# A change to a kernel

A Trainium2 kernel in Tile. Each change is traced through the code before it is run; then its result is given, and at the end why.

## The inputs

From the reference program:

~~~python
kernel_name = 'mk_decoder_preln_d1_seqx_r4_0e5453'
~~~

The reference program's inputs, by name, type and shape:

~~~text
x: float32 [8, 512, 256]
ctx_1024: float32 [8, 512, 256]
L0_attn_W_A: float32 [16, 256]
L0_attn_W_V: float32 [256, 256]
L0_attn_W_O: float32 [256, 256]
L0_attn_b_O: float32 [256]
L0_xattn_WK: float32 [256, 256]
L0_xattn_WV: float32 [256, 256]
L0_xattn_WQ: float32 [256, 256]
L0_ffn_router_w: float32 [256, 16]
L0_ffn_wg_r: float32 [16, 256, 64]
L0_ffn_wu_r: float32 [16, 256, 64]
L0_ffn_wd_r: float32 [16, 64, 256]
L0_ffn_wg_s: float32 [2, 256, 128]
L0_ffn_wu_s: float32 [2, 256, 128]
L0_ffn_wd_s: float32 [2, 128, 256]
~~~

## The kernel

This version passes the check below.

~~~python
from contextlib import ExitStack, nullcontext
import concourse.bass as bass
import concourse.tile as tile
from concourse import mybir
from concourse._compat import with_exitstack
from concourse.masks import make_causal_mask, make_identity
F32 = mybir.dt.float32
I32 = mybir.dt.int32
AF = mybir.ActivationFunctionType
ALU = mybir.AluOpType
AX = mybir.AxisListType
PSUM = bass.MemoryType.PSUM
DRAM = bass.MemoryType.DRAM
P = 128
B, S, D = 8, 512, 256
NT = S // P
KC = D // P
H, HD = 16, 16
NE = 16
MR = 64
NRT = NE * MR // P
NMT = NRT + 2
NSH = 2
GROUPS = ((0, 1, 2, 3, 4, 5, 6), (7,))
MIXED = 5
STAY = (4, 5, 6, 7)
XW = D + 2
FAR = float(1 << 16)
QT = 4
def n_tiles(g):
    n = (len(GROUPS[g]) * S * 2 + NE * (P - 1)) // P
    return -(-n // QT) * QT
EPS = 1e-5
ZW = P + S
HPT = 4
MASKED = -1e30
def merged(*lists):
    at = [((i + 0.5) / len(x), n, i) for n, x in enumerate(lists) for i in range(len(x))]
    return [lists[n][i] for _, n, i in sorted(at)]
def idle(n):
    return [lambda: None] * n
def named(names, steps):
    names = names.split()
    assert len(names) == len(steps)
    return dict(zip(names, steps))
BACK = "c00 c01 s0 c10 c11 s1 p0 p1 t20 sc0 sc1 t21 pt0 sc2 pt1 at0 sc3 at1 pt2 at2 pt3 t30 at3 t31 lg rt rk sd0 sd1 sd2 sd3 sd4 sd5 sd6 sd7"
FRONT = "tr0 tr1 z v0 v1 q0 q1 cv0 cv1 bias"
ORDER = """
c00 c01 s0 c10 c11 s1 +tr0 +tr1 -rk +v0 -h0 p0 p1 -sd0 -sd1 -sd2 +v1 -h1 t20 -sd3 -sd4 -sd5 -sd6 -sd7 +z sc0 sc1 t21 +q0 pt0 sc2 pt1
at0 sc3 at1 ++l0 pt2 +q1 at2 pt3 -d0 t30 at3 ++l1 +cv0 +cv1 +bias t31 lg -d1 rt
"""
ORDER6 = """
c00 c01 s0 c10 c11 s1 +tr0 +tr1 -rk +v0 p0 p1 -sd0 -sd1 -sd2 +v1 t20 -sd3 -sd4 -sd5 -sd6 -sd7 +z sc0 sc1 t21 +q0 pt0 sc2 pt1
at0 sc3 at1 pt2 +q1 at2 pt3 t30 at3 +cv0 +cv1 +bias t31 lg rt
"""
ORDER7 = """
--h0 c00 c01 --h1 -rk s0 c10 c11 s1 --d0 -sd0 -sd1 p0 p1 -sd2 -sd3 -sd4 -sd5 --d1 tab t20 -sd6 -sd7 -h0 sc0 sc1 tab1 t21 -h1 f0 f1 f2 pick pt0 sc2 pt1 -d0 at0 sc3 -d1 turn | at1 k0 k1 k2 k3 pt2 at2 pt3 t30 at3 t31 lg rt
"""
@with_exitstack
def decoder_layer(ctx: ExitStack, tc: tile.TileContext, x, ctxT, waT, wvT, woT, bo, wkT, xwv, wqT, wr, wg, wu, wd, out):
    nc = tc.nc
    const = ctx.enter_context(tc.tile_pool(name="const", bufs=1))
    sb = ctx.enter_context(tc.tile_pool(name="sb", bufs=2))
    small = ctx.enter_context(tc.tile_pool(name="small", bufs=4))
    dram = ctx.enter_context(tc.tile_pool(name="dram", bufs=2, space=DRAM))
    ps = ctx.enter_context(tc.tile_pool(name="ps", bufs=2, space=PSUM))
    st = [dict() for _ in range(B)]
    def load_x(b):
        st[b]["x"] = sb.tile([P, NT, D], F32, tag="x", bufs=4, name=f"x{b}")
        nc.sync.dma_start(out=st[b]["x"], in_=x[b].rearrange("(c p) d -> p c d", p=P))
    def load_ctx(b):
        st[b]["ctxT"] = sb.tile([P, KC, S], F32, tag="ctxT", bufs=1, name=f"ctxT{b}")
        nc.sync.dma_start(out=st[b]["ctxT"], in_=ctxT[b])
    load_x(0)
    ones = const.tile([P, P], F32, name="ones")
    nc.vector.memset(ones, 1.0)
    idle_p = ps.tile([P, 512], F32, tag="mm", bufs=3, name="idle_p")
    for i in range(14):
        nc.tensor.matmul(idle_p[:, :P], ones, ones, start=True, stop=True)
    ident = const.tile([P, P], F32, name="ident")
    make_identity(nc, ident)
    mask = const.tile([P, P], F32, name="mask")
    make_causal_mask(nc, mask, MASKED)
    power = const.tile([P, NT], F32, name="power")
    nc.gpsimd.memset(power, -0.5)
    rank_i = sb.tile([P, NT, NE], I32, tag="h", bufs=3, name="rank_i")
    nc.gpsimd.iota(rank_i, pattern=[[0, NT], [-1, NE]], base=NE, channel_multiplier=0)
    rank = const.tile([P, NT, NE], F32, name="rank")
    nc.vector.tensor_copy(rank, rank_i)
    before = const.tile([P, P], F32, name="before")
    nc.gpsimd.affine_select(out=before, in_=ones, compare_op=ALU.is_gt, fill=0.0, base=0, pattern=[[1, P]], channel_multiplier=-1)
    def counted(name, shape, pattern, channel):
        i = sb.tile(shape, I32, tag="h", bufs=3, name=f"{name}_i")
        nc.gpsimd.iota(i, pattern=pattern, base=0, channel_multiplier=channel)
        f = const.tile(shape, F32, name=name)
        nc.vector.tensor_copy(f, i)
        return f
    tok = counted("tok", [P, max(len(g) for g in GROUPS) * NT], [[S, max(len(g) for g in GROUPS)], [1, NT]], NT)
    expert_no = counted("expert_no", [P, NE], [[1, NE]], 0)
    def load(name, src, shape, tag=None):
        t = sb.tile(shape, F32, tag=tag, name=name) if tag else const.tile(shape, F32, name=name)
        nc.sync.dma_start(out=t, in_=src)
        return t
    wv_sb = const.tile([P, KC, D + H], F32, name="wv_sb")
    wa_sb = wv_sb[:, :, D:]
    nc.sync.dma_start(out=wa_sb, in_=waT)
    nc.sync.dma_start(out=wv_sb[:, :, :D], in_=wvT)
    wq_sb = load("wq_sb", wqT, [P, KC, D], "qT")
    wk_sb = load("wk_sb", wkT, [P, KC, D], "v2")
    load_ctx(0)
    xwv_sb = load("xwv_sb", xwv, [P, KC, D])
    load_x(1)
    wo_sb = load("wo_sb", woT, [P, KC, D])
    bo_sb = load("bo_sb", bo.partition_broadcast(P), [P, 1, D])
    wr_sb = const.tile([P, KC, 32], F32, name="wr_sb")
    nc.gpsimd.memset(wr_sb, 0.0)
    nc.sync.dma_start(out=wr_sb[:, :, :NE], in_=wr)
    wg_sb = load("wg_sb", wg[:, :, NRT * P:], [P, KC, NSH * P])
    wu_sb = load("wu_sb", wu[:, :, NRT * P:], [P, KC, NSH * P])
    wd_sb = load("wd_sb", wd[:, NRT:, :], [P, NSH, D])
    wgu_r = const.tile([P, 2, KC, NE * MR], F32, name="wgu_r")
    wdn_d = dram.tile([NE * MR, D], F32, tag="wdn_d", bufs=1, name="wdn_d")
    def load_experts():
        last = st[0]["T_ins"]
        for n, w in enumerate((wg, wu)):
            with tc.issue_after(last):
                last = nc.sync.dma_start(out=wgu_r[:, n], in_=w[:, :, :NE * MR]).ins
        for o in range(2):
            with tc.issue_after(last):
                last = nc.sync.dma_start(out=wdn_d.rearrange("(t o m) d -> o t m d", o=2, m=MR)[o], in_=wd[o * MR:(o + 1) * MR, :NRT, :].rearrange("m t d -> t m d")).ins
    blank = dram.tile([P, XW], F32, tag="blank", bufs=1, name="blank")
    def load_blank():
        t = sb.tile([P, XW], F32, tag="pr", bufs=2, name="blank_sb")
        nc.gpsimd.memset(t, 0.0)
        nc.gpsimd.memset(t[:, 0:1], FAR)
        nc.sync.dma_start(out=blank, in_=t)
    def put_blanks(g, e, behind):
        xg, n, m = grp[g]["xg"], grp[g]["n"], NE // 4 + (e == 3)
        with tc.issue_after(behind):
            ins = nc.sync.dma_start(
                out=bass.AP(xg.tensor, xg.offset + e * (NE // 4) * (n + P) * XW, [[(n + P) * XW, m], [XW, P], [1, XW]]),
                in_=bass.AP(blank.tensor, blank.offset, [[0, m], [XW, P], [1, XW]]),
            ).ins
        tc.declare_no_dep(ins, group=f"send{g}", reason="rows of different places")
        tc.add_to_no_dep_group(f"send{g}", ins)
    grp = []
    for g, bs in enumerate(GROUPS):
        n = len(bs) * S
        first = const.tile([P, NE], F32, name=f"first{g}")
        nc.vector.tensor_scalar(first, expert_no, float(n + P), float(P), ALU.mult, ALU.add)
        xg = dram.tile([NE * (n + P) + P, XW], F32, tag=f"xg{g}", bufs=1, name=f"xg{g}")
        grp.append({
            "g": g, "n": n, "first": first, "xg": xg,
            "yg": dram.tile([2 * n, D], F32, tag=f"yg{g}", bufs=1, name=f"yg{g}"),
        })
    nc.vector.tensor_scalar_mul(wa_sb, wa_sb, HD ** -0.5)
    qk_sb = const.tile([P, KC, D], F32, name="qk_sb")
    def make_qk():
        for m in range(KC):
            pq = ps.tile([P, 512], F32, tag="mm", bufs=3, name=f"pqk{m}")
            for k in range(KC):
                nc.tensor.matmul(pq[:, :D], wq_sb[:, k, m * P:(m + 1) * P], wk_sb[:, k, :], start=(k == 0), stop=(k == KC - 1))
            nc.scalar.mul(qk_sb[:, m, :], pq[:, :D], D ** -0.5)
    vh = const.tile([P, NT // 2, H, 2 * HD], F32, name="vh")
    half_i = sb.tile([P, 3], I32, tag="h", bufs=3, name="half_i")
    nc.gpsimd.iota(half_i, pattern=[[0, 3]], base=0, channel_multiplier=1)
    for i in range(2):
        nc.vector.tensor_single_scalar(half_i[:, i:i + 1], half_i[:, 2:3], 4 + i, ALU.logical_shift_right)
    half = const.tile([P, 3], F32, name="half")
    nc.vector.tensor_copy(half, half_i)
    own = half[:, 2:3]
    odd, even = half[:, 0:1], half[:, 1:2]
    nc.vector.scalar_tensor_tensor(odd, half[:, 1:2], -2.0, half[:, 0:1], ALU.mult, ALU.add)
    nc.vector.tensor_scalar(even, odd, -1.0, 1.0, ALU.mult, ALU.add)
    def measured(src, c, stats):
        nc.vector.bn_stats(stats["bn"][:, c, :], src[:, c, :])
        nc.vector.bn_aggr(stats["mv"][:, c, :], stats["bn"][:, c, :])
    def new_stats(b, n):
        return {
            "bn": small.tile([P, NT, 6], F32, tag="bn", name=f"bn{n}_{b}"),
            "mv": small.tile([P, NT, 2], F32, tag="mv", name=f"mv{n}_{b}"),
            "rs": small.tile([P, NT], F32, tag="rs", name=f"rs{n}_{b}"),
        }
    def normed(b, src, stats, n, cs, into=None):
        lo, hi = cs[0], cs[-1] + 1
        ve = small.tile([P, NT], F32, tag="ve", name=f"ve{n}_{b}_{lo}")
        nc.vector.tensor_scalar_add(ve[:, lo:hi], stats["mv"][:, lo:hi, 1], EPS)
        st[b].setdefault(("pow", n), []).append(nc.gpsimd.tensor_tensor(stats["rs"][:, lo:hi], ve[:, lo:hi], power[:, lo:hi], ALU.pow).ins)
        got = []
        for c in cs:
            xn = into[:, c, -D:] if into is not None else sb.tile([P, D], F32, tag="xn", bufs=2, name=f"xn{n}_{b}_{c}")
            nc.vector.tensor_scalar(
                xn, src[:, c, :], stats["mv"][:, c, 0:1], stats["rs"][:, c:c + 1], ALU.subtract, ALU.mult
            )
            got.append(xn)
        return got
    def transposed(b, xns, dst, n, cs):
        w = len(cs) * P
        for k in range(KC):
            pt = ps.tile([P, 512], F32, tag="tr", bufs=2, name=f"pt{n}_{b}_{cs[0]}_{k}")
            for i, xn in enumerate(xns):
                nc.tensor.transpose(pt[:, i * P:(i + 1) * P], xn[:, k * P:(k + 1) * P], ident)
            to = dst[:, k, cs[0] * P:cs[0] * P + w]
            if k == 0:
                nc.scalar.copy(to, pt[:, :w])
            else:
                nc.vector.tensor_copy(to, pt[:, :w])
    def ln1(b, cs):
        def f():
            s = st[b]
            if cs[0] == 0:
                s["st1"] = new_stats(b, 1)
                s["xn1"] = sb.tile([P, NT, D], F32, tag="xn1", bufs=1, name=f"xn1_{b}")
            for c in cs:
                measured(s["x"], c, s["st1"])
            normed(b, s["x"], s["st1"], 1, cs, s["xn1"])
        return f
    def steps_front(b):
        s = st[b]
        steps = []
        def tr1(cs):
            def f():
                if cs[0] == 0:
                    s["xnT"] = sb.tile([P, KC, S], F32, tag="xT", bufs=4, name=f"xnT{b}")
                transposed(b, [s["xn1"][:, c, :] for c in cs], s["xnT"], 1, cs)
            return f
        steps += [tr1([0, 1]), tr1([2, 3])]
        def zsoft():
            if b == 0:
                pz = ps.tile([P, 512], F32, tag="mm", bufs=3, name=f"pz{b}")
                for k in range(KC):
                    nc.tensor.matmul(pz[:H, :], wa_sb[:, k, :], s["xnT"][:, k, :], start=(k == 0), stop=(k == KC - 1))
                z = pz[:H, :].rearrange("h (i t) -> h i t", t=P)
            else:
                pz = ps.tile([P, 512], F32, tag="tr", bufs=2, name=f"pz{b}")
                for i in range(NT):
                    nc.tensor.transpose(pz[:H, i * P:(i + 1) * P], s["z"][:, i, :], ident)
                z = pz[:H, :].rearrange("h (i t) -> h i t", t=P)[:, :, ::-1]
            nm = small.tile([H, 1], F32, tag="znm", name=f"znm{b}")
            nc.vector.tensor_reduce(nm, pz[:H, :], AX.X, ALU.max, negate=True)
            zp = sb.tile([H, ZW], F32, tag="pr", bufs=2, name=f"zp{b}")
            nc.gpsimd.memset(zp[:, :P], 0.0)
            zs = small.tile([H, 1], F32, tag="zs", name=f"zs{b}")
            nc.scalar.activation(zp[:, P:].rearrange("h (i t) -> h i t", t=P), z, AF.Exp, bias=nm, accum_out=zs)
            zr = small.tile([H, 1], F32, tag="zr", name=f"zr{b}")
            nc.vector.reciprocal(zr, zs)
            s["zp_ins"] = nc.vector.tensor_scalar_mul(zp[:, P:], zp[:, P:], zr).ins
            zd = dram.tile([H, ZW], F32, tag="zd", name=f"zd{b}")
            nc.sync.dma_start(out=zd, in_=zp)
            s["T"] = []
            for q in range(H // HPT):
                t = sb.tile([P, HPT, S], F32, tag="T", bufs=4, name=f"T{b}_{q}")
                src = bass.AP(zd.tensor, zd.offset + q * HPT * ZW + 1, [[1, P], [ZW, HPT], [1, S]])
                s["T_ins"] = nc.sync.dma_start(out=t, in_=src).ins
                s["T"].append(t)
            if 2 <= b < 6:
                for g in range(2):
                    put_blanks(g, b - 2, s["T_ins"])
        steps.append(zsoft)
        def values(jp):
            def f():
                xr = sb.tile([P, KC, 2, P], F32, tag="h", bufs=3, name=f"xr{b}_{jp}")
                pair = s["xnT"][:, :, 2 * jp * P:2 * (jp + 1) * P]
                nc.scalar.copy(xr, pair.rearrange("p k (i t) -> p k i t", t=P)[:, :, :, ::-1])
                w = D if b == 0 else D + H
                if jp == 0 and b > 0:
                    s["z"] = small.tile([P, NT, H], F32, tag="z", bufs=1, name=f"z{b}")
                for i in range(2):
                    pv = ps.tile([P, 512], F32, tag="mm", bufs=3, name=f"pv{b}_{jp}_{i}")
                    for k in range(KC):
                        nc.tensor.matmul(pv[:, :w], xr[:, k, i, :], wv_sb[:, k, :w], start=(k == 0), stop=(k == KC - 1))
                    if b > 0:
                        nc.vector.tensor_copy(s["z"][:, 2 * jp + i, :], pv[:, D:w])
                    src = pv[:, :D].rearrange("p (h o d) -> p h o d", o=2, d=HD)
                    nc.scalar.copy(vh[:, jp, 0::2, i * HD:(i + 1) * HD], src[:, :, 0])
                    nc.vector.tensor_copy(vh[:, jp, 1::2, (1 - i) * HD:(2 - i) * HD], src[:, :, 1])
            return f
        steps += [values(0), values(1)]
        def queries(m):
            def f():
                if m == 0:
                    s["qT"] = sb.tile([P, KC, S], F32, tag="qT", name=f"qT{b}")
                pq = ps.tile([P, 512], F32, tag="mm", bufs=3, name=f"pq{b}_{m}")
                for k in range(KC):
                    nc.tensor.matmul(pq, qk_sb[:, k, m * P:(m + 1) * P], s["ctxT"][:, k, :], start=(k == 0), stop=(k == KC - 1))
                nc.scalar.copy(s["qT"][:, m, :], pq)
            return f
        def context_values(jp):
            def f():
                if jp == 0:
                    s["v2"] = sb.tile([P, NT, D], F32, tag="v2", name=f"v2_{b}")
                pv = ps.tile([P, 2, D], F32, tag="mm", bufs=3, name=f"pv2_{b}_{jp}")
                for i in range(2):
                    j = 2 * jp + i
                    for k in range(KC):
                        nc.tensor.matmul(pv[:, i, :], s["ctxT"][:, k, j * P:(j + 1) * P], xwv_sb[:, k, :], start=(k == 0), stop=(k == KC - 1))
                nc.scalar.copy(s["v2"][:, 2 * jp:2 * jp + 2, :], pv)
                if jp == 1 and b + 1 < B:
                    load_ctx(b + 1)
            return f
        def bias():
            nc.gpsimd.tensor_tensor(s["x"], s["x"], bo_sb.to_broadcast([P, NT, D]), ALU.add)
        steps += [queries(0), queries(1), context_values(0), context_values(1), bias]
        return named(FRONT, steps)
    def loaded(G, last, engine, ap, most):
        with tc.issue_after(G[last]) if last in G else nullcontext():
            return nc.values_load_multi_w_load_instructions(
                ap, [engine], min_val=0, max_val=most, skip_runtime_bounds_check_because="one-hot sums of constants and counts of rows, bounded by them")[1]
    def steps_back(b):
        s = st[b]
        steps = []
        def conv(hh, jp):
            def f():
                if hh == 0 and jp == 0:
                    s["oT"] = sb.tile([P, KC, S], F32, tag="oT", bufs=1, name=f"oT{b}")
                if jp == 0:
                    s["pc"] = [ps.tile([P, 512], F32, tag="mm", bufs=3, name=f"pc{b}_{hh}_{o}") for o in range(2)]
                for o in range(2):
                    for g in range(4):
                        h = 8 * hh + 2 * g + o
                        nc.tensor.matmul(
                            s["pc"][o][32 * g:32 * g + 32, 2 * jp * P:],
                            vh[:, jp, h, :],
                            s["T"][h // HPT][:, h % HPT, :S - 2 * jp * P],
                            start=(jp == 0),
                            stop=(jp == NT // 2 - 1),
                        )
            return f
        def summed(hh):
            def f():
                (pe, po), to = s["pc"], s["oT"][:, hh, :]
                late, moved = (sb.tile([P, S - P], F32, tag="h", bufs=3, name=f"late{b}_{hh}_{i}") for i in range(2))
                nc.scalar.mul(to, pe, even)
                nc.scalar.mul(late, po[:, :S - P], even)
                nc.vector.scalar_tensor_tensor(late, pe[:, :S - P], odd, late, ALU.mult, ALU.add)
                nc.vector.scalar_tensor_tensor(to, po, odd, to, ALU.mult, ALU.add)
                nc.vector.stream_shuffle(moved, late, [*range(HD, 2 * HD), *range(HD)])
                nc.vector.tensor_tensor(to[:, P:], to[:, P:], moved, ALU.add)
            return f
        for hh in range(2):
            steps += [conv(hh, 0), conv(hh, 1), summed(hh)]
        def proj(cp):
            def f():
                if cp == 0:
                    s["st2"] = new_stats(b, 2)
                    s["kT"] = sb.tile([P, KC, S], F32, tag="xT", bufs=4, name=f"kT{b}")
                po = ps.tile([P, 2, D], F32, tag="mm", bufs=3, name=f"po{b}_{cp}")
                for i in range(2):
                    c = 2 * cp + i
                    for k in range(KC):
                        nc.tensor.matmul(po[:, i, :], s["oT"][:, k, c * P:(c + 1) * P], wo_sb[:, k, :], start=(k == 0), stop=(k == KC - 1))
                xs = s["x"][:, 2 * cp:2 * cp + 2, :]
                nc.vector.tensor_tensor(xs, po, xs, ALU.add)
                for c in (2 * cp, 2 * cp + 1):
                    measured(s["x"], c, s["st2"])
                s["xn2", cp] = normed(b, s["x"], s["st2"], 2, [2 * cp, 2 * cp + 1])
            return f
        def tr2(cp):
            def f():
                transposed(b, s["xn2", cp], s["kT"], 2, [2 * cp, 2 * cp + 1])
            return f
        def scores(i):
            def f():
                w = (i + 1) * P
                pc = ps.tile([P, 512], F32, tag="mm", bufs=3, name=f"psc{b}_{i}")
                for k in range(KC):
                    nc.tensor.matmul(pc[:, :w], s["qT"][:, k, i * P:w], s["kT"][:, k, :w], start=(k == 0), stop=(k == KC - 1))
                nc.vector.tensor_tensor(pc[:, w - P:w], pc[:, w - P:w], mask, ALU.add)
                nm = small.tile([P, 1], F32, tag="nm", name=f"nm{b}_{i}")
                nc.vector.tensor_reduce(nm, pc[:, :w], AX.X, ALU.max, negate=True)
                pr = sb.tile([P, ZW], F32, tag="pr", bufs=2, name=f"pr{b}_{i}")
                sm = small.tile([P, 1], F32, tag="sm", name=f"sm{b}_{i}")
                nc.scalar.activation(pr[:, :w], pc[:, :w], AF.Exp, bias=nm, accum_out=sm)
                ri = small.tile([P, 1], F32, tag="ri", name=f"ri{b}_{i}")
                nc.vector.reciprocal(ri, sm)
                s["pr", i], s["ri", i] = pr, ri
            return f
        def probsT(i):
            def f():
                w = (i + 1) * P
                pt = ps.tile([P, 512], F32, tag="tr", bufs=2, name=f"ppt{b}_{i}")
                for j in range(i + 1):
                    nc.tensor.transpose(pt[:, j * P:(j + 1) * P], s["pr", i][:, j * P:(j + 1) * P], ident)
                s["pT", i] = sb.tile([P, S], F32, tag="pT", name=f"pT{b}_{i}")
                if i % 2 == 0:
                    nc.vector.tensor_copy(s["pT", i][:, :w], pt[:, :w])
                else:
                    nc.scalar.copy(s["pT", i][:, :w], pt[:, :w])
            return f
        def attend(i):
            def f():
                pa = ps.tile([P, 512], F32, tag="mm", bufs=3, name=f"pa{b}_{i}")
                for j in range(i + 1):
                    nc.tensor.matmul(pa[:, :D], s["pT", i][:, j * P:(j + 1) * P], s["v2"][:, j, :], start=(j == 0), stop=(j == i))
                xs = s["x"][:, i, :]
                nc.vector.scalar_tensor_tensor(xs, pa[:, :D], s["ri", i], xs, ALU.mult, ALU.add)
                if i == 0:
                    s["st3"] = new_stats(b, 3)
                    s["row"] = [sb.tile([P, NT, XW], F32, tag="row", bufs=2, name=f"row{b}_{r}") for r in range(2)]
                    s["x2T"] = sb.tile([P, KC, S], F32, tag="xT", bufs=4, name=f"x2T{b}")
                measured(s["x"], i, s["st3"])
                if i % 2 == 1:
                    s["xn3", i // 2] = normed(b, s["x"], s["st3"], 3, [i - 1, i], s["row"][0])
                    nc.gpsimd.tensor_copy(s["row"][1][:, i - 1:i + 1, 2:], s["row"][0][:, i - 1:i + 1, 2:])
            return f
        def tr3(cp):
            def f():
                transposed(b, s["xn3", cp], s["x2T"], 3, [2 * cp, 2 * cp + 1])
            return f
        steps += [proj(0), proj(1), tr2(0), scores(0), scores(1), tr2(1), probsT(0), scores(2), probsT(1), attend(0), scores(3),
                  attend(1), probsT(2), attend(2), probsT(3), tr3(0), attend(3), tr3(1)]
        def logits():
            pl = ps.tile([P, 512], F32, tag="mm", bufs=3, name=f"pl{b}")
            for k in range(KC):
                for c in range(NT):
                    nc.tensor.matmul(pl[32 * c:32 * c + 32, :P], wr_sb[:, k, :], s["x2T"][:, k, c * P:(c + 1) * P], start=(k == 0), stop=(k == KC - 1))
            s["lT"] = sb.tile([P, P], F32, tag="xn", bufs=2, name=f"lT{b}")
            nc.scalar.copy(s["lT"], pl[:, :P])
        def router():
            pl = ps.tile([P, 512], F32, tag="tr", bufs=2, name=f"plt{b}")
            nc.tensor.transpose(pl[:, :P], s["lT"], ident)
            pl3 = pl[:, :P].rearrange("p (c e) -> p c e", e=32)[:, :, :NE]
            n = [0]
            def new(shape):
                n[0] += 1
                return small.tile(shape, F32, tag=f"r{n[0]}", bufs=1, name=f"r{n[0]}_{b}")
            def wide(t):
                return t.unsqueeze(2).to_broadcast([P, NT, NE])
            tt, red = nc.vector.tensor_tensor, nc.vector.tensor_reduce
            lm, sh, e, su, rc, pb = new([P, NT]), new([P, NT, NE]), new([P, NT, NE]), new([P, NT]), new([P, NT]), new([P, NT, NE])
            red(lm, pl3, AX.X, ALU.max)
            tt(sh, pl3, wide(lm), ALU.subtract)
            nc.scalar.activation(e, sh, AF.Exp)
            red(su, e, AX.X, ALU.add)
            nc.vector.reciprocal(rc, su)
            tt(pb, e, wide(rc), ALU.mult)
            one, top = [], []
            left = pb
            for r in range(2):
                mx, eq, fi, oh = new([P, NT]), new([P, NT, NE]), new([P, NT]), new([P, NT, NE])
                red(mx, left, AX.X, ALU.max)
                tt(eq, left, wide(mx), ALU.is_equal)
                tt(eq, eq, rank, ALU.mult)
                red(fi, eq, AX.X, ALU.max)
                tt(oh, eq, wide(fi), ALU.is_equal)
                one.append(oh)
                top.append(mx)
                if r == 0:
                    left = new([P, NT, NE])
                    nc.vector.scalar_tensor_tensor(left, oh, -2.0, pb, ALU.mult, ALU.add)
            ts = new([P, NT])
            tt(ts, top[0], top[1], ALU.add)
            nc.vector.tensor_scalar_add(ts, ts, 1e-9)
            tr = new([P, NT])
            nc.vector.reciprocal(tr, ts)
            for r in range(2):
                tt(s["row"][r][:, :, 1], top[r], tr, ALU.mult)
            s["oh"] = one
        def ranked():
            g, bi = where[b]
            G = grp[g]
            tt, red = nc.vector.tensor_tensor, nc.vector.tensor_reduce
            both = small.tile([P, NT, NE], F32, tag="both", bufs=1, name=f"both{b}")
            tt(both, s["oh"][0], s["oh"][1], ALU.add)
            pk = ps.tile([P, 2, NT, NE], F32, tag="tr", bufs=2, name=f"pk{b}")
            nc.tensor.matmul(pk[:, 0], before, both, start=True, stop=True)
            nc.tensor.matmul(pk[:, 1], ones, both, start=True, stop=True)
            run = small.tile([P, NT + 1, NE], F32, tag="run", bufs=2, name=f"run{b}")
            nc.vector.tensor_copy(run[:, 0], G["first"] if bi == 0 else G["run"][:, NT])
            for c in range(NT):
                tt(run[:, c + 1], run[:, c], pk[:, 1, c], ALU.add)
            G["run"] = run
            at = small.tile([P, NT, NE], F32, tag="at", bufs=1, name=f"at{b}")
            tt(at, pk[:, 0], run[:, :NT], ALU.add)
            place = small.tile([P, 2, NT], I32, tag="place", bufs=2, name=f"place{b}")
            for r in range(2):
                hit = small.tile([P, NT, NE], F32, tag="hit", bufs=2, name=f"hit{b}_{r}")
                tt(hit, s["oh"][r], at, ALU.mult)
                spot = small.tile([P, NT], F32, tag="spot", bufs=2, name=f"spot{b}_{r}")
                red(spot, hit, AX.X, ALU.add)
                behind = nc.vector.tensor_copy(place[:, r], spot).ins
                with tc.issue_after(behind):
                    nc.vector.tensor_scalar_add(s["row"][r][:, :, 0], tok[:, bi * NT:(bi + 1) * NT], float(r * G["n"]))
            s["place"] = place
        def send(r, c):
            def f():
                g, bi = where[b]
                later = st[b + 1].get(("pow", 2)) if b + 1 < B else None
                if later is not None:
                    pin = later[0 if (r, c) < (0, 2) else 1]
                else:
                    pin = grp[0].get("put_ins")
                with tc.issue_after(pin) if pin is not None else nullcontext():
                    ins = nc.gpsimd.indirect_dma_start(
                        out=grp[g]["xg"][:, :],
                        out_offset=bass.IndirectOffsetOnAxis(ap=s["place"][:, r, c:c + 1], axis=0),
                        in_=s["row"][r][:, c, :],
                        in_offset=None,
                    ).ins
                if (bi, c, r) != (0, 0, 0):
                    tc.declare_no_dep(ins, group=f"send{g}", reason="rows of different places")
                tc.add_to_no_dep_group(f"send{g}", ins)
            return f
        steps += [logits, router, ranked, *[send(r, c) for r in range(2) for c in range(NT)]]
        return named(BACK, steps)
    def steps_shared(b):
        s = st[b]
        steps = []
        def hidden(mt):
            def f():
                pg = ps.tile([P, 512], F32, tag="gu", bufs=3, name=f"pg{b}_{mt}")
                pu = ps.tile([P, 512], F32, tag="gu", bufs=3, name=f"pu{b}_{mt}")
                for w, p in ((wg_sb, pg), (wu_sb, pu)):
                    for k in range(KC):
                        nc.tensor.matmul(p, w[:, k, mt * P:(mt + 1) * P], s["x2T"][:, k, :], start=(k == 0), stop=(k == KC - 1))
                h = sb.tile([P, S], F32, tag="h", bufs=3, name=f"h{b}_{mt}")
                nc.scalar.activation(h, pg, AF.Tanh, scale=0.5)
                nc.vector.scalar_tensor_tensor(h, h, 1.0, pg, ALU.add, ALU.mult)
                nc.vector.scalar_tensor_tensor(h, h, 0.5, pu, ALU.mult, ALU.mult)
                s["h", mt] = h
            return f
        steps += [hidden(mt) for mt in range(NSH)]
        def down(cp):
            def f():
                pd = ps.tile([P, 2, D], F32, tag="gu", bufs=3, name=f"pd{b}_{cp}")
                for i in range(2):
                    c = 2 * cp + i
                    for mt in range(NSH):
                        nc.tensor.matmul(pd[:, i, :], s["h", mt][:, c * P:(c + 1) * P], wd_sb[:, mt, :], start=(mt == 0), stop=(mt == NSH - 1))
                xs = s["x"][:, 2 * cp:2 * cp + 2, :]
                nc.vector.tensor_tensor(xs, pd, xs, ALU.add)
                if cp == 1 and b not in STAY:
                    s["kept"] = dram.tile([P, NT, D], F32, tag="kept", bufs=B, name=f"kept{b}")
                    nc.scalar.dma_start(out=s["kept"], in_=s["x"])
            return f
        steps += [down(cp) for cp in range(2)]
        return named("h0 h1 d0 d1", steps)
    def tiled(g):
        G = grp[g]
        T = n_tiles(g)
        tt = nc.vector.tensor_tensor
        def new(n, shape=(P, NE), dt=F32):
            return small.tile(list(shape), dt, tag=n, bufs=1, name=f"{n}_{g}")
        def per_tile(n, of, dt=F32):
            w, out = new("held"), new(n, (P, 1), dt)
            tt(w, here, of, ALU.mult)
            nc.vector.tensor_reduce(out, w, AX.X, ALU.add)
            return out
        n = new("count")
        tt(n, G["run"][:, NT], G["first"], ALU.subtract)
        whole = new("whole", dt=I32)
        nc.vector.tensor_scalar_add(whole, n, float(P - 1))
        nc.vector.tensor_single_scalar(whole, whole, 7, ALU.logical_shift_right)
        tl = new("tl")
        nc.vector.tensor_copy(tl, whole)
        end = new("end")
        nc.vector.tensor_tensor_scan(end, ones[:, :NE], tl, 0.0, ALU.mult, ALU.add)
        begin = new("begin")
        tt(begin, end, tl, ALU.subtract)
        here = new("here")
        nc.vector.tensor_scalar(here, begin, own, None, ALU.is_le)
        nc.vector.scalar_tensor_tensor(here, end, own, here, ALU.is_gt, ALU.mult)
        past = new("past")
        nc.vector.tensor_scalar(past, begin, own, -float(P), ALU.subtract, ALU.mult)
        ex = per_tile("ex", expert_no)
        row = new("row")
        tt(row, past, G["first"], ALU.add)
        fit = new("fit")
        nc.vector.scalar_tensor_tensor(fit, G["run"][:, NT], -float(P), row, ALU.add, ALU.min)
        last = new("last", (P, 1))
        nc.vector.tensor_reduce(last, here, AX.X, ALU.add)
        nc.vector.tensor_scalar(last, last, -float(NE * (G["n"] + P)), float(NE * (G["n"] + P)), ALU.mult, ALU.add)
        row0 = per_tile("row0", fit)
        tt(row0, row0, last, ALU.add)
        G["table"] = row0, ex
        tt(row, row, fit, ALU.subtract)
        G["had"] = per_tile("had", row)
    def tabled(g):
        G = grp[g]
        T = n_tiles(g)
        pt = ps.tile([P, 512], F32, tag="tr", bufs=2, name=f"ptab{g}")
        for i, a in enumerate(G["table"]):
            nc.tensor.transpose(pt[:1, i * P:(i + 1) * P], a, ident)
        G["row0"] = const.tile([1, T], I32, name=f"row0_{g}")
        nc.vector.tensor_copy(G["row0"], pt[:1, :T])
        had = small.tile([P, T], F32, tag="hit", bufs=2, name=f"had_of{g}")
        nc.vector.tensor_scalar_mul(had, ident[:, :T], G["had"])
        nc.tensor.matmul(pt[:, 2 * P:2 * P + T], ones, had, start=True, stop=True)
        G["far"] = const.tile([P, T], F32, name=f"far{g}")
        nc.vector.tensor_scalar(G["far"], pt[:, 2 * P:2 * P + T], own, FAR, ALU.is_gt, ALU.mult)
        G["col"] = const.tile([1, T], I32, name=f"col{g}")
        nc.vector.tensor_scalar_mul(G["col"], pt[:1, P:P + T], float(MR))
    def steps_routed(g):
        G = grp[g]
        steps = []
        def fetch(q):
            def f():
                xs = sb.tile([P, QT, XW], F32, tag="T" if g else "xs", bufs=4 if g else 3, name=f"xs{g}_{q}")
                r0s = loaded(G, "sp", mybir.EngineType.SP, G["row0"][:, q * QT:(q + 1) * QT], NE * (G["n"] + P))
                for i, r0 in enumerate(r0s):
                    G["sp"] = nc.sync.dma_start(out=xs[:, i, :], in_=G["xg"][bass.ds(r0, P), :]).ins
                G["xs", q] = xs
            return f
        def pick(q):
            def f():
                wgu = sb.tile([P, QT, 2, KC, MR], F32, tag="wgu", bufs=2, name=f"wgu{g}_{q}")
                es = loaded(G, "act", mybir.EngineType.Activation, G["col"][:, q * QT:(q + 1) * QT], (NE - 1) * MR)
                for i, e in enumerate(es):
                    G["act"] = nc.scalar.copy(wgu[:, i], wgu_r[:, :, :, bass.ds(e, MR)]).ins
                wdn = sb.tile([P, QT // 2, D], F32, tag="wdn", bufs=3, name=f"wdn{g}_{q}")
                for eng, name, engine, i0, cols in (
                    (nc.scalar, "act", None, 2, es[2:]),
                    (nc.sync, "sp", mybir.EngineType.SP, 0, G["col"][:, q * QT:q * QT + 2]),
                ):
                    if engine is not None:
                        cols = loaded(G, name, engine, cols, (NE - 1) * MR)
                    for i, e in enumerate(cols):
                        G[name] = eng.dma_start(out=wdn[i * MR:(i + 1) * MR, i0 // 2, :], in_=wdn_d[bass.ds(e, MR), :]).ins
                G["wgu", q], G["wdn", q] = wgu, wdn
            return f
        def turn(q):
            def f():
                xs = G["xs", q]
                G["to", q] = small.tile([P, QT], I32, tag="to", bufs=8, name=f"to{g}_{q}")
                nc.vector.tensor_tensor(G["to", q], xs[:, :, 0], G["far"][:, q * QT:(q + 1) * QT], ALU.max)
                G["w", q] = small.tile([P, QT], F32, tag="w", bufs=8, name=f"w{g}_{q}")
                nc.vector.tensor_copy(G["w", q], xs[:, :, 1])
                xT = sb.tile([P, KC, QT, P], F32, tag="xsT", name=f"xsT{g}_{q}")
                for k in range(KC):
                    pt = ps.tile([P, 512], F32, tag="tr", bufs=2, name=f"pxt{g}_{q}_{k}")
                    for i in range(QT):
                        nc.tensor.transpose(pt[:, i * P:(i + 1) * P], xs[:, i, 2 + k * P:2 + (k + 1) * P], ident)
                    to = xT[:, k].rearrange("p i t -> p (i t)")
                    if k == 0:
                        nc.scalar.copy(to, pt)
                    else:
                        nc.vector.tensor_copy(to, pt)
                G["xT", q] = xT
            return f
        def hidden(q):
            def f():
                wgu, xT = G["wgu", q], G["xT", q]
                p = ps.tile([P, 2, QT // 2, P], F32, tag="gu", bufs=3, name=f"pgu{g}_{q}")
                for n in range(2):
                    for j in range(QT // 2):
                        for k in range(KC):
                            for o in range(2):
                                i = 2 * j + o
                                nc.tensor.matmul(p[o * MR:(o + 1) * MR, n, j, :], wgu[:, i, n, k, :], xT[:, k, i, :], start=(k == 0), stop=(k == KC - 1))
                h = sb.tile([P, QT // 2, P], F32, tag="rh", bufs=2, name=f"rh{g}_{q}")
                nc.scalar.activation(h, p[:, 0], AF.Tanh, scale=0.5)
                nc.vector.scalar_tensor_tensor(h, h, 1.0, p[:, 0], ALU.add, ALU.mult)
                G["h_ins", q] = nc.vector.scalar_tensor_tensor(h, h, 0.5, p[:, 1], ALU.mult, ALU.mult).ins
                G["h", q] = h
            return f
        def down(q):
            def f():
                h, wdn = G["h", q], G["wdn", q]
                tag = "mm" if g or q >= MIXED else "gu"
                py = [ps.tile([P, QT // 2, D], F32, tag=tag, bufs=3, name=f"py{g}_{q}_{o}") for o in range(2)]
                for j in range(QT // 2):
                    for o in range(2):
                        nc.tensor.matmul(py[o][:, j, :], h[o * MR:(o + 1) * MR, j, :], wdn[o * MR:(o + 1) * MR, j, :], start=True, stop=True)
                if g == 0:
                    y = [sb.tile([P, D], F32, tag="y", bufs=8, name=f"y{g}_{q}_{i}") for i in range(QT)]
                else:
                    y = sb.tile([P, QT, D], F32, tag="xT", bufs=4, name=f"y{g}_{q}")
                    y = [y[:, i, :] for i in range(QT)]
                for o in range(2):
                    for j in range(QT // 2):
                        i = 2 * j + o
                        w = G["w", q][:, i:i + 1]
                        if j == 0:
                            nc.scalar.mul(y[i], py[o][:, j, :], w)
                        else:
                            nc.vector.tensor_scalar_mul(y[i], py[o][:, j, :], w)
                G["y", q] = y
            return f
        def put(q, n):
            def f():
                o, j = divmod(n, 2)
                i = 2 * j + o
                ins = nc.gpsimd.indirect_dma_start(
                    out=G["yg"][:, :],
                    out_offset=bass.IndirectOffsetOnAxis(ap=G["to", q][:, i:i + 1], axis=0),
                    in_=G["y", q][i],
                    in_offset=None,
                    bounds_check=2 * G["n"] - 1,
                    oob_is_err=False,
                ).ins
                if (q, n) != (0, 0):
                    tc.declare_no_dep(ins, group=f"take{g}", reason="rows of different tokens")
                tc.add_to_no_dep_group(f"take{g}", ins)
                G["put_ins"] = ins
            return f
        nq = n_tiles(g) // QT
        first = [lambda: tiled(g), lambda: tabled(g), *[fetch(q) for q in range(3)], pick(0), turn(0)]
        quads = []
        for q in range(nq + 2):
            x = [pick(q + 1), turn(q + 1)] if q + 1 < nq else []
            x += [put(q - 2, 2)] if q > 1 else []
            x += [hidden(q)] if q < nq else []
            x += [put(q - 2, 3)] if q > 1 else []
            x += [down(q - 1)] if 0 < q <= nq else []
            x += [fetch(q + 3)] if q + 3 < nq else []
            x += [put(q - 1, 0), put(q - 1, 1)] if 0 < q <= nq else []
            quads.append(x)
        return first, quads
    def steps_join(g):
        G = grp[g]
        steps = []
        def keep(bi):
            def f():
                b = GROUPS[g][bi]
                if bi < 2:
                    x = sb.tile([P, NT, D], F32, tag=("xn1", "ctxT")[bi], bufs=1, name=f"xj{b}")
                else:
                    if bi == 2:
                        G["xj"] = sb.tile([P, 2, NT, D], F32, tag="T", bufs=4, name="xj")
                    x = G["xj"][:, bi - 2]
                nc.sync.dma_start(out=x, in_=st[b]["kept"])
                G["xj", bi] = x
            return f
        def take(bi):
            def f():
                y = []
                for r in range(2):
                    tag, bufs = (("qT", 2), ("v2", 2), ("row", 2))[GROUPS[g][bi] % 3]
                    y.append(sb.tile([P, NT, D], F32, tag=tag, bufs=bufs, name=f"yj{GROUPS[g][bi]}_{r}"))
                    rows = r * G["n"] + bi * S
                    nc.sync.dma_start(out=y[r], in_=G["yg"][rows:rows + S, :].rearrange("(p c) d -> p c d", c=NT))
                G["yj", bi] = y
            return f
        def join(bi):
            def f():
                b = GROUPS[g][bi]
                x, y = st[b]["x"] if b in STAY else G["xj", bi], G["yj", bi]
                with tc.issue_after(grp[1]["h_ins", min(bi + 4, n_tiles(1) // QT - 1)]) if g == 0 else nullcontext():
                    for r in range(2):
                        nc.vector.tensor_tensor(x, x, y[r], ALU.add)
                (nc.scalar if bi > 1 or g else nc.sync).dma_start(out=out[b].rearrange("(c p) d -> p c d", p=P), in_=x)
            return f
        n = len(GROUPS[g])
        return [keep(bi) for bi in range(n) if GROUPS[g][bi] not in STAY], [take(bi) for bi in range(n)], [join(bi) for bi in range(n)]
    where = {b: (g, i) for g, bs in enumerate(GROUPS) for i, b in enumerate(bs)}
    first, quads = steps_routed(0)
    first1, quads1 = steps_routed(1)
    ln = [[ln1(b, [0, 1]), ln1(b, [2, 3])] for b in range(B)]
    fronts, backs = [steps_front(b) for b in range(B)], [steps_back(b) for b in range(B)]
    shared = [steps_shared(b) for b in range(B)]
    for f in ln[0]:
        f()
    for n in FRONT.split():
        if n == "q0":
            make_qk()
        fronts[0][n]()
    with tc.issue_after(st[0]["zp_ins"]):
        for f in ln[1]:
            f()
    keeps, takes, joins = steps_join(0)
    def iteration(b):
        x = dict(backs[b])
        if b > 0:
            x |= {f"-{n}": f for n, f in [*shared[b - 1].items(), *backs[b - 1].items()]}
        if b > 1:
            x |= {f"--{n}": f for n, f in shared[b - 2].items()}
        if b + 1 < B:
            x |= {f"+{n}": f for n, f in fronts[b + 1].items()}
        if b + 2 < B:
            x |= named("++l0 ++l1", ln[b + 2])
        if b == B - 1:
            x |= {"tab": first[0], "tab1": first[1], "f0": first[2], "f1": first[3], "f2": first[4], "pick": first[5], "turn": first[6]}
            x |= {f"k{i}": f for i, f in enumerate(keeps)}
        order = ORDER6 if b == B - 2 else ORDER7 if b == B - 1 else ORDER
        return [[x[n] for n in part.split() if n in x] for part in order.split("|")]
    def flat(x):
        return [f for y in x for f in y]
    for b in range(B - 1):
        if b + 2 < B:
            load_x(b + 2)
        for f in iteration(b)[0]:
            f()
        if b == 0:
            load_blank()
        if b == 1:
            load_experts()
    head, attention = iteration(B - 1)
    for f in head:
        f()
    n = MIXED
    for f in merged(attention, flat(quads[:n])):
        f()
    late = list(shared[B - 1].values())
    last = backs[B - 1]
    sorting = [last["rk"], first1[0], first1[1]]
    for i in range(8):
        sorting += [last[f"sd{i}"], *idle(1)]
    sorting += idle(7) + first1[2:-1]
    for f in merged(flat(quads[n:]), sorting + idle(1)):
        f()
    first1[-1]()
    tail = merged(flat(quads1), idle(30) + late)
    done, taken = 0, []
    for f in tail:
        f()
        if ("h_ins", 3) in grp[1]:
            for f in takes[:3 if done == 0 else 0]:
                if f not in taken:
                    taken.append(f)
                    f()
        while done < len(joins) and ("h_ins", min(done + 4, n_tiles(1) // QT - 1)) in grp[1]:
            joins[done]()
            if done + 3 < len(takes):
                takes[done + 3]()
            done += 1
    keeps, takes, joins = steps_join(1)
    for f in [*takes, *joins]:
        f()
_OUTS = [((B, S, D), "float32")]
def _laid_out(i):
    import numpy as np
    def rows(a):
        return a.reshape(-1, P, a.shape[-1]).transpose(1, 0, 2)
    def experts(r, s):
        return rows(np.concatenate([r.transpose(1, 0, 2).reshape(D, -1), s.transpose(1, 0, 2).reshape(D, -1)], axis=1))
    ctxT = i["ctx_1024"].reshape(B, S, KC, P).transpose(0, 3, 2, 1)
    return {
        "x": i["x"],
        "ctxT": ctxT,
        "waT": rows(i["L0_attn_W_A"].T),
        "wvT": rows(i["L0_attn_W_V"].T),
        "woT": rows(i["L0_attn_W_O"].T),
        "bo": i["L0_attn_b_O"].reshape(1, D),
        "wkT": rows(i["L0_xattn_WK"].T),
        "xwv": rows(i["L0_xattn_WV"]),
        "wqT": rows(i["L0_xattn_WQ"].T),
        "wr": rows(i["L0_ffn_router_w"]),
        "wg": experts(i["L0_ffn_wg_r"], i["L0_ffn_wg_s"]),
        "wu": experts(i["L0_ffn_wu_r"], i["L0_ffn_wu_s"]),
        "wd": rows(np.concatenate([i["L0_ffn_wd_r"].reshape(-1, D), i["L0_ffn_wd_s"].reshape(-1, D)], axis=0)),
    }
def kernel(**inputs):
    import numpy as _np
    import concourse.bacc as _bacc
    import concourse.tile as _tile
    from concourse import mybir as _mybir
    from concourse.bass_utils import run_bass_kernel_spmd as _run
    nc = _bacc.Bacc("TRN2", target_bir_lowering=False, num_devices=1)
    arrays, args = {}, []
    for name, a in _laid_out({k: _np.asarray(v) for k, v in inputs.items()}).items():
        a = _np.ascontiguousarray(a)
        arrays[f"in_{name}_dram"] = a
        args.append(nc.dram_tensor(f"in_{name}_dram", a.shape, _mybir.dt.from_np(a.dtype), kind="ExternalInput").ap())
    for i, (shape, dtype) in enumerate(_OUTS):
        dt = _mybir.dt.from_np(_np.dtype(dtype))
        args.append(nc.dram_tensor(f"out_{i}_dram", shape, dt, kind="ExternalOutput").ap())
    with _tile.TileContext(nc) as tc:
        decoder_layer(tc, *args)
    r = _run(nc, [arrays], core_ids=[0])
    return r.results[0]["out_0_dram"]
~~~

## The check

Each version is built for the chip and then run in the instruction-level simulator with its race detector on. The run must end, and the outputs must be finite and agree with the reference within bounds. A version can fail by a data race, a semaphore race, a deadlock, NaN or inf, wrong values, a read of memory that it has not written, or a refusal by the build. The simulator fills memory that was never written with NaN and refuses most reads of bytes that still belong to an earlier tile. Tile gives a tile its slot at its first write; tiles of one tag take their slots in the order in which the code first writes them, while other ready work may be reordered; a deadlock over slots is found when the kernel is built.

## Change 1, to the kernel above

~~~diff
--- before.py
+++ after.py
@@ -22,7 +22,7 @@
 NMT = NRT + 2
 NSH = 2
 GROUPS = ((0, 1, 2, 3, 4, 5, 6), (7,))
-MIXED = 5
+MIXED = 8
 STAY = (4, 5, 6, 7)
 XW = D + 2
 FAR = float(1 << 16)
@@ -151,7 +151,7 @@
         xg = dram.tile([NE * (n + P) + P, XW], F32, tag=f"xg{g}", bufs=1, name=f"xg{g}")
         grp.append({
             "g": g, "n": n, "first": first, "xg": xg,
-            "yg": dram.tile([2 * n, D], F32, tag=f"yg{g}", bufs=1, name=f"yg{g}"),
+            "yg": dram.tile([2 * n if g == 0 else n_tiles(g) * P, D], F32, tag=f"yg{g}", bufs=1, name=f"yg{g}"),
         })
     nc.vector.tensor_scalar_mul(wa_sb, wa_sb, HD ** -0.5)
     qk_sb = const.tile([P, KC, D], F32, name="qk_sb")
@@ -472,6 +472,7 @@
             G["run"] = run
             at = small.tile([P, NT, NE], F32, tag="at", bufs=1, name=f"at{b}")
             tt(at, pk[:, 0], run[:, :NT], ALU.add)
+            s["at"] = at
             place = small.tile([P, 2, NT], I32, tag="place", bufs=2, name=f"place{b}")
             for r in range(2):
                 hit = small.tile([P, NT, NE], F32, tag="hit", bufs=2, name=f"hit{b}_{r}")
@@ -573,8 +574,33 @@
         row0 = per_tile("row0", fit)
         tt(row0, row0, last, ALU.add)
         G["table"] = row0, ex
+        G["begin"], G["count"] = begin, n
         tt(row, row, fit, ALU.subtract)
         G["had"] = per_tile("had", row)
+    def found(b):
+        g, bi = where[b]
+        G, s = grp[g], st[b]
+        tt = nc.vector.tensor_tensor
+        def new(n, dt=F32):
+            return small.tile([P, NT, NE], dt, tag=n, bufs=1, name=f"f{n}_{b}")
+        def wide(t):
+            return t.unsqueeze(1).to_broadcast([P, NT, NE])
+        k, ki, u = new("r2"), new("r3", I32), new("r6")
+        tt(k, s["at"], wide(G["first"]), ALU.subtract)
+        nc.vector.tensor_copy(ki, k)
+        nc.vector.tensor_single_scalar(ki, ki, 7, ALU.logical_shift_right)
+        nc.vector.tensor_copy(u, ki)
+        nc.vector.tensor_scalar(u, u, float(P), float(P), ALU.mult, ALU.add)
+        tt(u, u, wide(G["count"]), ALU.subtract)
+        nc.vector.scalar_tensor_tensor(u, u, 0.0, k, ALU.max, ALU.add)
+        nc.vector.scalar_tensor_tensor(u, wide(G["begin"]), float(P), u, ALU.mult, ALU.add)
+        s["found"] = small.tile([P, 2, NT], I32, tag="place", bufs=2, name=f"found{b}")
+        for r in range(2):
+            hit = small.tile([P, NT, NE], F32, tag="hit", bufs=2, name=f"fhit{b}_{r}")
+            tt(hit, s["oh"][r], u, ALU.mult)
+            spot = small.tile([P, NT], F32, tag="spot", bufs=2, name=f"fspot{b}_{r}")
+            nc.vector.tensor_reduce(spot, hit, AX.X, ALU.add)
+            nc.vector.tensor_copy(s["found"][:, r], spot)
     def tabled(g):
         G = grp[g]
         T = n_tiles(g)
@@ -621,8 +647,9 @@
         def turn(q):
             def f():
                 xs = G["xs", q]
-                G["to", q] = small.tile([P, QT], I32, tag="to", bufs=8, name=f"to{g}_{q}")
-                nc.vector.tensor_tensor(G["to", q], xs[:, :, 0], G["far"][:, q * QT:(q + 1) * QT], ALU.max)
+                if g == 0:
+                    G["to", q] = small.tile([P, QT], I32, tag="to", bufs=8, name=f"to{g}_{q}")
+                    nc.vector.tensor_tensor(G["to", q], xs[:, :, 0], G["far"][:, q * QT:(q + 1) * QT], ALU.max)
                 G["w", q] = small.tile([P, QT], F32, tag="w", bufs=8, name=f"w{g}_{q}")
                 nc.vector.tensor_copy(G["w", q], xs[:, :, 1])
                 xT = sb.tile([P, KC, QT, P], F32, tag="xsT", name=f"xsT{g}_{q}")
@@ -661,10 +688,11 @@
                 for j in range(QT // 2):
                     for o in range(2):
                         nc.tensor.matmul(py[o][:, j, :], h[o * MR:(o + 1) * MR, j, :], wdn[o * MR:(o + 1) * MR, j, :], start=True, stop=True)
-                if g == 0:
+                if g == 0 and (q < MIXED or q % 2 == 0):
                     y = [sb.tile([P, D], F32, tag="y", bufs=8, name=f"y{g}_{q}_{i}") for i in range(QT)]
                 else:
                     y = sb.tile([P, QT, D], F32, tag="xT", bufs=4, name=f"y{g}_{q}")
+                    G["y4", q] = y
                     y = [y[:, i, :] for i in range(QT)]
                 for o in range(2):
                     for j in range(QT // 2):
@@ -678,6 +706,10 @@
             return f
         def put(q, n):
             def f():
+                if g == 1:
+                    if n == 1:
+                        store(q)
+                    return
                 o, j = divmod(n, 2)
                 i = 2 * j + o
                 ins = nc.gpsimd.indirect_dma_start(
@@ -693,6 +725,8 @@
                 tc.add_to_no_dep_group(f"take{g}", ins)
                 G["put_ins"] = ins
             return f
+        def store(q):
+            nc.scalar.dma_start(out=G["yg"][q * QT * P:(q + 1) * QT * P, :].rearrange("(i p) d -> p i d", p=P), in_=G["y4", q])
         nq = n_tiles(g) // QT
         first = [lambda: tiled(g), lambda: tabled(g), *[fetch(q) for q in range(3)], pick(0), turn(0)]
         quads = []
@@ -792,7 +826,7 @@
         f()
     late = list(shared[B - 1].values())
     last = backs[B - 1]
-    sorting = [last["rk"], first1[0], first1[1]]
+    sorting = [last["rk"], first1[0], first1[1], lambda: found(B - 1)]
     for i in range(8):
         sorting += [last[f"sd{i}"], *idle(1)]
     sorting += idle(7) + first1[2:-1]
@@ -813,9 +847,19 @@
             if done + 3 < len(takes):
                 takes[done + 3]()
             done += 1
-    keeps, takes, joins = steps_join(1)
-    for f in [*takes, *joins]:
-        f()
+    x = st[B - 1]["x"]
+    y = [sb.tile([P, NT, D], F32, tag="qT", bufs=2, name=f"yl{r}") for r in range(2)]
+    for c in range(NT):
+        for r in range(2):
+            nc.gpsimd.indirect_dma_start(
+                out=y[r][:, c, :],
+                out_offset=None,
+                in_=grp[1]["yg"][:, :],
+                in_offset=bass.IndirectOffsetOnAxis(ap=st[B - 1]["found"][:, r, c:c + 1], axis=0),
+            )
+        for r in range(2):
+            nc.vector.tensor_tensor(x[:, c, :], x[:, c, :], y[r][:, c, :], ALU.add)
+        nc.sync.dma_start(out=out[B - 1, c * P:(c + 1) * P], in_=x[:, c, :])
 _OUTS = [((B, S, D), "float32")]
 def _laid_out(i):
     import numpy as np
~~~

### Trace

1. The hunks, in order.
- `MIXED = 8`: moves the merge split `quads[:n]` and, in `down`, the PSUM tag choice "gu"/"mm".
- `yg` of group 1 becomes `n_tiles(1) * P` rows.
- `s["at"] = at` keeps a handle; `G["begin"], G["count"]` keep two more.
- New `found(b)`: vector work in tags r2, r3, r6, hit, spot, place.
- `turn`: no "to" tile for group 1.
- `down`: odd q >= 8 of group 0 goes to tag "xT"; `G["y4", q]` is stored.
- `put`/`store`: group 1 writes whole quads by `nc.scalar.dma_start` instead of scattering.
- `sorting` gains `found(B - 1)`.
- The ending: eight gathers into tag "qT", adds, and four stores replace `steps_join(1)`.

2. Sizes. Group 0: (7*512*2 + 16*127)//128 = 9200//128 = 71, rounded up to 72 tiles, so nq = 18. Group 1: (1024 + 2032)//128 = 23, rounded up to 24 tiles, so nq = 6. The new `yg1` has 3072 rows. `store(q)` covers rows 512q to 512q+511; q = 0 ends at 511, q = 3 at 2047, q = 5 at 3071. All rows are covered exactly, provided that all six stores run.

3. Do they run? `quads` holds `[put(q - 1, 0), put(q - 1, 1)] if 0 < q <= nq`, so put(0,1) is in quad 1 and put(5,1) in quad 6, each behind `down(q - 1)`, which sets `G["y4", q]`. The puts with n of 0, 2, 3 return at once. `G["put_ins"]` of group 1 is no longer set, but its only reader is `grp[0].get("put_ins")`. `G["to", q]` of group 1 had its only reader in the indirect put, which is now skipped. Closed.

4. Does `found` name the row that `store` wrote? The store puts tile i, partition p, at (4q+i)*128+p. In `tiled`, a tile with t = own - begin starts at `min(run - P, first + 128t)`, where the final run is first + count. Take expert count 200 and begin 3.
- Row k = 50: t = 0, u = 128 - 200, clamped to 0, so 50 + 384 = 434. Tile 3 starts at first + 0, position 50: 3*128 + 50 = 434.
- Row k = 150: t = 1, u = 256 - 200 = 56, plus 150, plus 384 = 590. Tile 4 starts at first + 72, position 78: 512 + 78 = 590.
- Count 40, k = 10, begin 0: u = 88, plus 10 = 98. The tile starts at first - 88; position 98.
The arithmetic agrees. Rows repeated in two tiles hold the same result, and the index selects one.

5. Are `begin`, `count` and `at` right on every partition? `run` adds `pk[:, 1]`, a product with `ones`, so every partition holds the totals; `end` scans the free axis; `begin` subtracts `tl`. `begin` and `count` do not depend on the partition, and no later line of `tiled` writes them (`row` and `fit` are separate tiles). For b = 7, bi = 0, so `run[:, 0]` copies `G["first"]` and `at - first` is the rank k, including earlier chunks. Ranks are non-negative small integers, so the int32 copy, the shift and the fp32 sums are exact. Unchosen experts are finite and multiplied by a zero of `oh`.

6. Do the tags of `found` destroy something live? Counting `new` in `router`: lm 1, sh 2, e 3, su 4, rc 5, pb 6, then mx, eq, fi, oh = 7 to 10, left 11, then 12 to 15. r2, r3, r6 are sh, e, pb, all [P,NT,NE] and dead after router 7. The one-hots in r10 and r15 stay. "place" has two slots: place7 must outlive the sends of batch 7, and found7 follows place6, whose `-sd` sends are in ORDER7. "at", "begin" and "count" have one slot each with no later tile. "hit" and "spot" retire normally. `tiled(1)` precedes `found` in `sorting`. Closed.

7. Could a blank or unused tile bring NaN into `yg1`? Every tile of group 1 is now stored, useful or not. The rows ahead of each expert come from `put_blanks` (128 zero rows per expert, weight 0), and unused tiles are sent by `last` to NE*(n+P), the seventeenth blank block. For count < 128 the tile reaches at most 128 rows back into that expert's block. Nothing unwritten is read.

8. MIXED and PSUM. `down(0..7)` uses "gu": two py tiles plus one pgu of three slots, the same mix the first five quads had. `quads[8]` runs hidden(8) and then down(7), still "gu"; down(8) onward takes "mm", after attention's code. hidden(8) needs one slot and down(7) two; each is drained by scalar or vector without needing the next. `send` of batch 7 pins on a put already created, and both run on gpsimd. Closed.

9. Tag "xT", four slots of 4 KiB: is y0_q [P,4,256] the same size? 4*256*4 = 4096 bytes, as [P,2,512]. The order of first writes is xnT7, kT6, x2T6, kT7, x2T7, then y0_9, 11, 13, 15, 17, then y1_0 to y1_5. x2T7 is held until `late`, which runs near the end of the tail. Could y0_15 wait for x2T7's slot while `late` waits for y0_15? With strict rotation it would be the fourth tile after x2T7, and late's "gu" tiles come after group 1's hidden work, which needs rh slots freed by down(16), whose py tiles need y0_15's evacuation: a cycle. Slots, however, come from a free pool, not by fixed rotation. The other three are available: kT6's, x2T6's (after shared 6) and kT7's. Each y0 tile is freed by its four puts, which are in program order within two quads and need no later y tile. So y0_15 takes the slot of y0_9, and y1 tiles cycle likewise behind stores. This closes on the free pool, and is the weakest closure here.

10. Even q >= 8 keep tag "y": four of eight tiles per quad, less pressure than before. `G["y", q]` is a list of slices in the other branch, and the put reads one [P,D] slice. The put's weights and `to` tiles are unchanged for group 0.

11. The fetches of group 1 at the end of `sorting`: rk, tiled, tabled, found, eight sends with idles, seven idles, then `first1[2:-1]`. `merged` keeps each list's order, so the sends of batch 7 precede the fetches. pick1(0) falls near 0.95 of the merge, after pick(17) near 0.78, so wgu order is kept and hidden(16) and hidden(17) free the slots.

12. The gathers. yl0 and yl1 in "qT", [P,4,256], 4 KiB, follow yj6, freed by join 6. All seven joins fire in the tail, since `min(done + 4, 5)` is met at hidden(5). Each gather reads `yg1[:, :]`, so it depends on all six stores; the Trainium skill says a dependent DMA must wait for the earlier one's completion semaphore, and Tile tracks this dependency since nothing declares it away. The indirect DMA is on gpsimd, as the skill requires, without a cast. The largest index is below 3072, so no bounds check is needed.

13. Token layout: x is "(c p) d -> p c d", `oh` has chunk c from `x2T[:, k, c*P...]`, and `found[:, r, c]` matches `x[:, c, :]`. The store goes to `out[7, c*128:(c+1)*128]`. The weights were applied in `down`, and `late`'s shared additions into x7 precede these adds in code and are tracked.

14. Weighing. The index algebra, lifetimes and coverage close. The riskiest new access is the "xT" reuse beside x2T7, closed by free-pool allocation; next is the gather, closed by full stores and tracked dependencies. The forecast is a pass, with a build deadlock over "xT" as the main alternative.

Verdict before the run: it passes the check (chance of passing: 83 in 100).

### Result

The version passed the check. It also gave the right result on a Trainium2 chip.

## Why change 1 passed

A near version failed with a data race:

~~~text
RaceCondition: Single-core race (core 0)
WRITE(yg1_150) without proper synchronization with prior op WRITE(yg1_150) that updates DMAHW5_49 to 608, but this WRITE only waited on DMAHW5_49 >= 592. Both are SDMA packets (numbered per (queue, engine) ring, over the whole run, in the order their producers registered them): prior is packets on HWDGE queue of Activation (qActDynamicHW) engines 0,1,2,3,4,5,6,7,8,9,10,11,12,13,14,15 (#66 on engine 0); current is packets on HWDGE queue of Activation (qActDynamicHW) engines 0,1,2,3,4,5,6,7,8,9,10,11,12,13,14,15 (#67 on engine 0): the two DMAs spray these bytes over their engines differently (or [cut]
[cut]
~~~

From that version to this one (the hunks that bear on the fault; 3 others are left out):

~~~diff
--- before.py
+++ after.py
@@ -152,5 +152,5 @@
         grp.append({
             "g": g, "n": n, "first": first, "xg": xg,
-            "yg": dram.tile([2 * n, D] if g == 0 else [NE * (n + P) + P, D], F32, tag=f"yg{g}", bufs=1, name=f"yg{g}"),
+            "yg": dram.tile([2 * n if g == 0 else n_tiles(g) * P, D], F32, tag=f"yg{g}", bufs=1, name=f"yg{g}"),
         })
     nc.vector.tensor_scalar_mul(wa_sb, wa_sb, HD ** -0.5)
@@ -574,6 +575,31 @@
         tt(row0, row0, last, ALU.add)
         G["table"] = row0, ex
+        G["begin"], G["count"] = begin, n
         tt(row, row, fit, ALU.subtract)
         G["had"] = per_tile("had", row)
+    def found(b):
+        g, bi = where[b]
+        G, s = grp[g], st[b]
+        tt = nc.vector.tensor_tensor
+        def new(n, dt=F32):
+            return small.tile([P, NT, NE], dt, tag=n, bufs=1, name=f"f{n}_{b}")
+        def wide(t):
+            return t.unsqueeze(1).to_broadcast([P, NT, NE])
+        k, ki, u = new("r2"), new("r3", I32), new("r6")
+        tt(k, s["at"], wide(G["first"]), ALU.subtract)
+        nc.vector.tensor_copy(ki, k)
+        nc.vector.tensor_single_scalar(ki, ki, 7, ALU.logical_shift_right)
+        nc.vector.tensor_copy(u, ki)
+        nc.vector.tensor_scalar(u, u, float(P), float(P), ALU.mult, ALU.add)
+        tt(u, u, wide(G["count"]), ALU.subtract)
+        nc.vector.scalar_tensor_tensor(u, u, 0.0, k, ALU.max, ALU.add)
+        nc.vector.scalar_tensor_tensor(u, wide(G["begin"]), float(P), u, ALU.mult, ALU.add)
+        s["found"] = small.tile([P, 2, NT], I32, tag="place", bufs=2, name=f"found{b}")
+        for r in range(2):
+            hit = small.tile([P, NT, NE], F32, tag="hit", bufs=2, name=f"fhit{b}_{r}")
+            tt(hit, s["oh"][r], u, ALU.mult)
+            spot = small.tile([P, NT], F32, tag="spot", bufs=2, name=f"fspot{b}_{r}")
+            nc.vector.tensor_reduce(spot, hit, AX.X, ALU.add)
+            nc.vector.tensor_copy(s["found"][:, r], spot)
     def tabled(g):
         G = grp[g]
@@ -700,10 +727,5 @@
             return f
         def store(q):
-            r0s = loaded(G, "act", mybir.EngineType.Activation, G["row0"][:, q * QT:(q + 1) * QT], NE * (G["n"] + P))
-            for i, r0 in enumerate(r0s):
-                G["act"] = ins = nc.scalar.dma_start(out=G["yg"][bass.ds(r0, P), :], in_=G["y", q][i]).ins
-                if (q, i) != (0, 0):
-                    tc.declare_no_dep(ins, group=f"take{g}", reason="the same rows or different ones")
-                tc.add_to_no_dep_group(f"take{g}", ins)
+            nc.scalar.dma_start(out=G["yg"][q * QT * P:(q + 1) * QT * P, :].rearrange("(i p) d -> p i d", p=P), in_=G["y4", q])
         nq = n_tiles(g) // QT
         first = [lambda: tiled(g), lambda: tabled(g), *[fetch(q) for q in range(3)], pick(0), turn(0)]
@@ -834,5 +856,5 @@
                 out_offset=None,
                 in_=grp[1]["yg"][:, :],
-                in_offset=bass.IndirectOffsetOnAxis(ap=st[B - 1]["place"][:, r, c:c + 1], axis=0),
+                in_offset=bass.IndirectOffsetOnAxis(ap=st[B - 1]["found"][:, r, c:c + 1], axis=0),
             )
         for r in range(2):
~~~

The easiest break was two stores into group 1's `yg` touching the same rows. The near version stored each tile at `bass.ds(r0, P)`. `tiled` clamps an expert's last start to `run - P`, and unused tiles all get `NE * (G["n"] + P)`, so ranges can overlap or coincide. Its `declare_no_dep(..., reason="the same rows or different ones")` removed the ordering. The message fits: a write of yg1 on the Activation queue waited for 592 where its predecessor raises the semaphore to 608, one DMA's 16 short. Which tiles met is not named; likely such a pair.

The passing line writes `q * QT * P:(q + 1) * QT * P`: six disjoint blocks of 512 rows filling 3072, without a declared exemption. The fixed rows need a new index, which `found` forms as begin*128 + max(0, 128*(k//128 + 1) - count) + k, matching the clamped starts. The final gathers use it and read all of `yg`, so they depend on the stores.

The deciding rule is the message's: overlapping DMA writes need a wait. The Trainium skill agrees that sharing an issuing queue does not order DMA completion. Whether the near version's overlap harms a chip is not run; overlapped rows of an expert carry the same tokens' results.

The trace in hindsight. Steps 2 and 4 decided it: 6 × 512 = 3072 rows covered exactly, and the index lands on the stored row (434, 590 and 98 all recount). Recounted: 72 and 24 tiles, r2/r3/r6 as `sh`, `e`, `pb`, pick positions 0.78 and 0.95. Step 2 gives the disjointness, but no step asks outright whether two stores can collide; step 14 ranks "xT" reuse first instead. Step 9 rests on free-pool allocation and step 12 on Tile tracking the gather's dependency, neither printed in the kernel. The build, the simulator pass and the correct chip result settle both for this program.

To carry over. When a scatter is replaced by block stores that are exempted from dependencies, check whether clamped or default starts make the blocks overlap; if the stores move to fixed disjoint rows, recompute the reader's index with short, clamped and full counts.
